# Causal time attention, banded frequency attention and a GELU feed-forward layer

A Trainium2 kernel in Tile, and a series of changes to it. Each change is traced through the code, then its result is given.

`fold` merges the norm scales and biases into the weights and computes a flag; at run time the flag selects `bounded_path`, whose softmax needs no maximum, or `shifted_path`, which subtracts it. `bounded_path` builds a list of groups: all `OverTime` groups, which store to `x1` in DRAM, then runs of eight `OverBands` groups followed by eight `FeedForward` groups that share the `x2` tiles. `run` is a software pipeline over that list: iteration n loads a group eleven places ahead, takes statistics, normalizes, turns and fetches groups a few places ahead, computes scores for group n, and weighs and outputs groups n-1 and n-2. In `run`, tensor, vector, scalar and gpsimd instructions pass through `InOrder` and keep program order on their engine, while the DMAs on `nc.sync` are not wrapped. Tile derives the semaphores from reads, writes and slot releases, and all PSUM tiles of this path share eight one-bank slots under tag `ps`.

## The inputs

The reference program's inputs, by name, type and shape:

~~~text
x: float32 [2, 256, 128, 128]
L0_conv_ln_t_w: float32 [128]
L0_conv_ln_t_b: float32 [128]
L0_conv_t_wi: float32 [384, 128]
L0_conv_t_bi: float32 [384]
L0_conv_t_wo: float32 [128, 128]
L0_conv_t_bo: float32 [128]
L0_conv_ln_f_w: float32 [128]
L0_conv_ln_f_b: float32 [128]
L0_conv_f_wi: float32 [384, 128]
L0_conv_f_bi: float32 [384]
L0_conv_f_wo: float32 [128, 128]
L0_conv_f_bo: float32 [128]
L0_conv_ln_n_w: float32 [128]
L0_conv_ln_n_b: float32 [128]
L0_conv_w1: float32 [512, 128]
L0_conv_b1: float32 [512]
L0_conv_w2: float32 [128, 512]
L0_conv_b2: float32 [128]
~~~

## The kernel

This version passes the check below.

~~~python
import math
from contextlib import ExitStack
from functools import partial
import concourse.bass as bass
import concourse.tile as tile
from concourse import mybir
from concourse.masks import make_identity
from concourse._compat import with_exitstack
F32 = mybir.dt.float32
BF16 = mybir.dt.bfloat16
I32 = mybir.dt.int32
AF = mybir.ActivationFunctionType
ALU = mybir.AluOpType
AX = mybir.AxisListType
PSUM = bass.MemoryType.PSUM
DRAM = bass.MemoryType.DRAM
P = 128
H = 4
D = 32
BAND = 16
EPS = 1e-5
NEG = -1e38
NT = 4
GA = 8
GB = 16
RUN = 32
SAFE = 30.0
LARGE = 1e20
EXP_SET = "natural_log_exp_and_others"
class Consts:
    pass
def load_constants(ctx, tc, x, t_wiT, t_woT, f_wiT, f_woT, w1T, w2T, cols, rows):
    nc = tc.nc
    B, T, FB, C = x.shape
    k = Consts()
    k.NI = w1T.shape[1] // P
    const = ctx.enter_context(tc.tile_pool(name="const", bufs=1))
    k.const = const
    k.cols = const.tile([P, 16], F32, name="cols_sb")
    nc.sync.dma_start(k.cols, cols)
    k.rows = const.tile([P, 3, C], F32, name="rows_sb")
    for i in range(3):
        nc.sync.dma_start(k.rows[:, i, :], rows[i : i + 1, :].partition_broadcast(P).squeeze(1))
    def weight(src, n, name):
        t = const.tile([P, n], F32, name=name)
        nc.scalar.dma_start(t, src)
        return t
    k.wiT = (weight(t_wiT, 3 * C, "t_wiT_sb"), weight(f_wiT, 3 * C, "f_wiT_sb"))
    k.woT = (weight(t_woT, C, "t_woT_sb"), weight(f_woT, C, "f_woT_sb"))
    k.w1T = weight(w1T, k.NI * P, "w1T_sb")
    k.w2T = const.tile([P, k.NI, C], F32, name="w2T_sb")
    nc.scalar.dma_start(k.w2T, w2T.rearrange("(j p) c -> p j c", p=P))
    k.ident = const.tile([P, P], F32, name="ident")
    make_identity(nc, k.ident)
    k.mhalf = const.tile([P, NT], F32, name="mhalf")
    nc.vector.memset(k.mhalf, -0.5)
    dram = ctx.enter_context(tc.tile_pool(name="dram", bufs=1, space=DRAM))
    k.x1 = [dram.tile([T, FB, C], F32, name=f"x1_{b}") for b in range(B)]
    return k
def shifted_path(tc, k, x, out):
    nc = tc.nc
    B, T, FB, C = x.shape
    NI = k.NI
    NC_T = T // P
    scale = 1.0 / math.sqrt(D)
    with ExitStack() as ctx:
        gconst = ctx.enter_context(tc.tile_pool(name="gconst", bufs=1))
        xpool = ctx.enter_context(tc.tile_pool(name="gx", bufs=3))
        work = ctx.enter_context(tc.tile_pool(name="gwork", bufs=3))
        small = ctx.enter_context(tc.tile_pool(name="gsmall", bufs=6))
        ps_s = ctx.enter_context(tc.tile_pool(name="gps_s", bufs=2, space=PSUM))
        ps = ctx.enter_context(tc.tile_pool(name="gps", bufs=4, space=PSUM))
        ident_b = gconst.tile([P, P], BF16, name="ident_b")
        nc.vector.tensor_copy(ident_b, k.ident)
        mask_t = gconst.tile([P, 3, P], BF16, name="mask_t")
        nc.gpsimd.memset(mask_t, 0.0)
        for n in (0, 2):
            nc.gpsimd.affine_select(
                out=mask_t[:, n, :], in_=mask_t[:, n, :], compare_op=ALU.is_ge, fill=NEG, base=0,
                pattern=[[-1, P]], channel_multiplier=1,
            )
        mask_f = gconst.tile([P, NT, P], BF16, name="mask_f")
        nc.gpsimd.memset(mask_f, 0.0)
        for s in (1, -1):
            nc.gpsimd.affine_select(
                out=mask_f, in_=mask_f, compare_op=ALU.is_ge, fill=NEG, base=BAND,
                pattern=[[0, NT], [-s, P]], channel_multiplier=s,
            )
        bqs = []
        for i in (2, 7):
            t = gconst.tile([P, 1], F32, name=f"bqs{i}")
            nc.vector.tensor_scalar_mul(t, k.cols[:, i : i + 1], scale)
            bqs.append(t)
        def col(i):
            return k.cols[:, i : i + 1]
        def norm_transposed(src, w_col, b_col):
            stats = small.tile([P, NT, 6], F32, name="stats")
            mv = small.tile([P, NT, 2], F32, name="mv")
            for i in range(NT):
                nc.vector.bn_stats(stats[:, i, :], src(i))
                nc.vector.bn_aggr(mv[:, i, :], stats[:, i, :])
            rstd = small.tile([P, NT], F32, name="rstd")
            nc.gpsimd.tensor_scalar(rstd, mv[:, :, 1], EPS, None, ALU.add)
            nc.gpsimd.tensor_tensor(rstd, rstd, k.mhalf, ALU.pow)
            xh = work.tile([P, NT, C], F32, name="xh")
            xp = ps.tile([P, NT * P], F32, name="xp", tag="ps")
            for i in range(NT):
                nc.vector.tensor_scalar(
                    xh[:, i, :], src(i), mv[:, i, 0:1], rstd[:, i : i + 1], ALU.subtract, ALU.mult
                )
                nc.tensor.transpose(xp[:, i * P : (i + 1) * P], xh[:, i, :], k.ident)
            xnT = work.tile([P, NT * P], F32, name="xnT")
            nc.scalar.activation(xnT, xp, AF.Identity, bias=col(b_col), scale=col(w_col))
            return xnT
        def attention(src, dst, which, banks, mask, exp_after):
            c0 = 5 * which
            xnT = norm_transposed(src, c0, c0 + 1)
            wi, wo = k.wiT[which], k.woT[which]
            qp = ps.tile([P, NT * P], F32, name="qp", tag="ps")
            nc.tensor.matmul(qp, wi[:, 0:C], xnT, start=True, stop=True)
            qT = work.tile([P, NT * P], F32, name="qT")
            nc.scalar.activation(qT, qp, AF.Identity, bias=bqs[which], scale=scale)
            kp = ps.tile([P, NT * P], F32, name="kp", tag="ps")
            nc.tensor.matmul(kp, wi[:, C : 2 * C], xnT, start=True, stop=True)
            kT = work.tile([P, NT * P], F32, name="kT")
            nc.scalar.activation(kT, kp, AF.Identity, bias=col(c0 + 3), scale=1.0)
            vp = ps.tile([P, NT, C], F32, name="vp", tag="ps")
            for i in range(NT):
                nc.tensor.matmul(
                    vp[:, i], xnT[:, i * P : (i + 1) * P], wi[:, 2 * C : 3 * C], start=True, stop=True
                )
            v = work.tile([P, NT, C], F32, name="v")
            nc.vector.tensor_copy(v, vp)
            pT = {}
            for bi, (rows_, _) in enumerate(banks):
                nb = sum(len(ks) for _, _, ks in rows_)
                nr = len(rows_)
                for hp in range(H // 2):
                    sp = ps_s.tile([P, 2, 512], F32, name="sp")
                    for j in range(2):
                        nc.tensor.matmul(
                            sp[:, j, 0 : nb * P], ident_b, mask.rearrange("p a b -> p (a b)"),
                            start=True, stop=False,
                        )
                    for ri, (qi, n, ks) in enumerate(rows_):
                        for j in range(2):
                            r = slice((2 * hp + j) * D, (2 * hp + j + 1) * D)
                            nc.tensor.matmul(
                                sp[:, j, n * P : (n + len(ks)) * P],
                                qT[r, qi * P : (qi + 1) * P],
                                kT[r, ks[0] * P : (ks[-1] + 1) * P],
                                start=False, stop=(ri == nr - 1),
                            )
                    nmax = small.tile([P, 2, nr], F32, name="nmax")
                    if nr == nb:
                        nc.vector.tensor_reduce(
                            nmax, sp[:, :, 0 : nb * P].rearrange("p j (n k) -> p j n k", k=P),
                            AX.X, ALU.max, negate=True,
                        )
                    else:
                        for ri, (_, n, ks) in enumerate(rows_):
                            nc.vector.tensor_reduce(
                                nmax[:, :, ri : ri + 1], sp[:, :, n * P : (n + len(ks)) * P],
                                AX.X, ALU.max, negate=True,
                            )
                    p = work.tile([P, 2, nb * P], F32, name="p", tag="p")
                    rsum = small.tile([P, 2, nr], F32, name="rsum")
                    for j in range(2):
                        for ri, (_, n, ks) in enumerate(rows_):
                            e = nc.scalar.activation(
                                p[:, j, n * P : (n + len(ks)) * P],
                                sp[:, j, n * P : (n + len(ks)) * P],
                                AF.Exp, bias=nmax[:, j, ri : ri + 1], scale=1.0,
                                accum_out=rsum[:, j, ri : ri + 1],
                            )
                            order_act(e, exp_after)
                            last_exp[0] = e.ins
                    nc.vector.reciprocal(rsum, rsum)
                    if nr == nb:
                        pv = p.rearrange("p j (n k) -> p (j n) k", k=P)
                        nc.gpsimd.tensor_tensor(
                            pv, pv,
                            rsum.rearrange("p j n -> p (j n)").unsqueeze(2).to_broadcast([P, 2 * nb, P]),
                            ALU.mult,
                        )
                    else:
                        for ri, (_, n, ks) in enumerate(rows_):
                            pv = p[:, :, n * P : (n + len(ks)) * P]
                            nc.gpsimd.tensor_tensor(
                                pv, pv, rsum[:, :, ri : ri + 1].to_broadcast([P, 2, len(ks) * P]),
                                ALU.mult,
                            )
                    for j in range(2):
                        tp = ps.tile([P, 512], F32, name="tp", tag="ps")
                        for n in range(nb):
                            nc.tensor.transpose(
                                tp[:, n * P : (n + 1) * P], p[:, j, n * P : (n + 1) * P], k.ident
                            )
                        t = work.tile([P, nb * P], F32, name="pT", tag="pT", bufs=6)
                        if j == 0:
                            nc.vector.tensor_copy(t, tp[:, 0 : nb * P])
                        else:
                            nc.scalar.copy(t, tp[:, 0 : nb * P])
                        pT[bi, 2 * hp + j] = t
            op = ps.tile([P, NT * P], F32, name="op", tag="ps")
            for bi, (_, cols_) in enumerate(banks):
                for c, (ki, n, m, qi) in enumerate(cols_):
                    first = c == 0 or qi >= cols_[c - 1][3] + cols_[c - 1][2]
                    last = c == len(cols_) - 1 or cols_[c + 1][3] >= qi + m
                    for h in range(H):
                        r = slice(h * D, (h + 1) * D)
                        nc.tensor.matmul(
                            op[r, qi * P : (qi + m) * P], v[:, ki, r], pT[bi, h][:, n * P : (n + m) * P],
                            start=first, stop=last,
                        )
            oT = work.tile([P, NT * P], F32, name="oT")
            nc.scalar.activation(oT, op, AF.Identity, bias=col(c0 + 4), scale=1.0)
            yp = ps.tile([P, NT, C], F32, name="yp", tag="ps")
            for i in range(NT):
                nc.tensor.matmul(yp[:, i], oT[:, i * P : (i + 1) * P], wo, start=True, stop=True)
            nc.vector.tensor_tensor(dst, yp, dst, ALU.add)
        last_exp = [None]
        last_gelu = [None]
        def order_act(ins, after):
            if after is not None:
                tc.add_manual_dep(
                    ins.ins, after.name,
                    mybir.DependencyInfo(mybir.DependencyClass.NoSync, mybir.DependencyReason.DATA),
                    reason="activation tables",
                )
        seq_per = NT // NC_T
        banks_t = []
        for s in range(seq_per):
            a = s * NC_T
            banks_t.append(([(a, 0, [a]), (a + 1, 1, [a, a + 1])], [(a, 0, 2, a), (a + 1, 2, 1, a + 1)]))
        for b in range(B):
            xv = x[b].rearrange("(o p) f c -> p o f c", p=P)
            x1v = k.x1[b].rearrange("(o p) f c -> p o f c", p=P)
            for f0 in range(0, FB, GA):
                xt = xpool.tile([P, GA, NC_T, C], F32, name="xt", tag="x")
                for o in range(NC_T):
                    nc.sync.dma_start(xt[:, :, o, :], xv[:, o, f0 : f0 + GA, :])
                for g in range(0, GA, seq_per):
                    cur = xt[:, g : g + seq_per].rearrange("p f o c -> p (f o) c")
                    rd = work.tile([P, NT, C], F32, name="rd")
                    nc.gpsimd.tensor_tensor(
                        rd, cur, k.rows[:, 0:1, :].to_broadcast([P, NT, C]), ALU.add
                    )
                    attention(lambda i: cur[:, i, :], rd, 0, banks_t, mask_t, None)
                    for o in range(NC_T):
                        nc.sync.dma_start(
                            x1v[:, o, f0 + g : f0 + g + seq_per, :],
                            rd.rearrange("p (f o) c -> p f o c", o=NC_T)[:, :, o, :],
                        )
        banks_f = [([(i, i, [i]) for i in range(NT)], [(i, i, 1, i) for i in range(NT)])]
        for b in range(B):
            x1v = k.x1[b].rearrange("t f c -> f t c")
            outv = out[b].rearrange("t f c -> f t c")
            for t0 in range(0, T, GB):
                xt = xpool.tile([P, GB, C], F32, name="xb", tag="x")
                nc.sync.dma_start(xt, x1v[:, t0 : t0 + GB, :])
                x2 = xpool.tile([P, GB, C], F32, name="x2", tag="x2", bufs=2)
                nc.gpsimd.tensor_tensor(
                    x2, xt, k.rows[:, 1:2, :].to_broadcast([P, GB, C]), ALU.add
                )
                after = last_gelu[0]
                for g in range(0, GB, NT):
                    attention(
                        lambda i: xt[:, g + i, :], x2[:, g : g + NT, :], 1, banks_f, mask_f, after
                    )
                after = last_exp[0]
                for g in range(0, GB, NT):
                    cur = x2[:, g : g + NT, :]
                    xnT = norm_transposed(lambda i: cur[:, i, :], 10, 11)
                    hT = work.tile([P, NI, NT * P], F32, name="hT", bufs=2)
                    for j in range(NI):
                        hp_ = ps.tile([P, NT * P], F32, name="hp", tag="ps")
                        nc.tensor.matmul(hp_, k.w1T[:, j * P : (j + 1) * P], xnT, start=True, stop=True)
                        e = nc.scalar.activation(hT[:, j, :], hp_, AF.Gelu, bias=col(12 + j), scale=1.0)
                        order_act(e, after)
                        last_gelu[0] = e.ins
                    res = work.tile([P, NT, C], F32, name="res")
                    nc.gpsimd.tensor_tensor(
                        res, cur, k.rows[:, 2:3, :].to_broadcast([P, NT, C]), ALU.add
                    )
                    zp = ps.tile([P, NT, C], F32, name="zp", tag="ps")
                    for i in range(NT):
                        for j in range(NI):
                            nc.tensor.matmul(
                                zp[:, i], hT[:, j, i * P : (i + 1) * P], k.w2T[:, j, :],
                                start=(j == 0), stop=(j == NI - 1),
                            )
                    nc.vector.tensor_tensor(res, zp, res, ALU.add)
                    nc.sync.dma_start(outv[:, t0 + g : t0 + g + NT, :], res)
def fold(tc, k):
    nc = tc.nc
    const = k.const
    C = P
    scale = 1.0 / math.sqrt(D)
    def col(i):
        return k.cols[:, i : i + 1]
    k.ones = const.tile([P, P], F32, name="ones")
    nc.vector.memset(k.ones, 1.0)
    k.wf, k.wn, k.bq, k.orow = [], [], [], []
    tests = const.tile([P, 6], F32, name="tests")
    with tc.tile_pool(name="foldp", bufs=2) as fp, tc.tile_pool(name="foldps", bufs=1, space=PSUM) as pp:
        for a in range(2):
            c0 = 5 * a
            wi, wo = k.wiT[a], k.woT[a]
            bp = pp.tile([P, 2], F32, name="bp")
            nc.tensor.matmul(bp[:, 0:1], wi[:, 0:C], col(c0 + 1), start=True, stop=True)
            nc.tensor.matmul(bp[:, 1:2], wi[:, 2 * C : 3 * C], col(c0 + 1), start=True, stop=True)
            bq = const.tile([P, 1], F32, name=f"bq{a}")
            nc.vector.tensor_scalar(bq, bp[:, 0:1], col(c0 + 2), scale, ALU.add, ALU.mult)
            bv = fp.tile([P, 1], F32, name="bv")
            nc.vector.tensor_tensor(bv, bp[:, 1:2], col(c0 + 4), ALU.add)
            wf = const.tile([P, 3 * C], F32, name=f"wf{a}")
            nc.vector.tensor_scalar(wf[:, 0:C], wi[:, 0:C], col(c0), scale, ALU.mult, ALU.mult)
            nc.vector.tensor_scalar(wf[:, C : 3 * C], wi[:, C : 3 * C], col(c0), None, ALU.mult)
            wn = const.tile([P, C], F32, name=f"wn{a}")
            nc.vector.tensor_scalar(wn, wo, -1.0, None, ALU.mult)
            bvb = fp.tile([P, P], F32, name="bvb")
            nc.vector.tensor_scalar(bvb, k.ones, bv, None, ALU.mult)
            op = pp.tile([P, C], F32, name="op")
            nc.tensor.matmul(op, bvb, wo, start=True, stop=True)
            orow = const.tile([P, C], F32, name=f"orow{a}")
            nc.vector.tensor_tensor(orow, op, k.rows[:, a, :], ALU.add)
            brp = pp.tile([1, P], F32, name="brp")
            nc.tensor.matmul(brp, bq, k.ident, start=True, stop=True)
            br = fp.tile([1, P], F32, name="br")
            nc.vector.tensor_copy(br, brp)
            gq = pp.tile([P, P], F32, name="gq")
            nc.tensor.matmul(gq, wf[:, 0:C], wf[:, 0:C], start=True, stop=False)
            nc.tensor.matmul(gq, br, br, start=False, stop=True)
            gk = pp.tile([P, P], F32, name="gk")
            nc.tensor.matmul(gk, wf[:, C : 2 * C], wf[:, C : 2 * C], start=True, stop=True)
            gs = fp.tile([P, P], F32, name="gs")
            nc.vector.tensor_copy(gs, gq)
            nc.vector.tensor_tensor(gs, gk, gs, ALU.mult)
            for h in range(H):
                r = slice(h * D, (h + 1) * D)
                nc.vector.tensor_reduce(tests[r, 3 * a : 3 * a + 1], gs[r, r], AX.X, ALU.add)
            for j, w in ((1, wf[:, 2 * C : 3 * C]), (2, wo)):
                sq = fp.tile([P, P], F32, name="sq")
                nc.vector.tensor_tensor(sq, w, w, ALU.mult)
                nc.vector.tensor_reduce(tests[:, 3 * a + j : 3 * a + j + 1], sq, AX.X, ALU.add)
            k.wf.append(wf)
            k.wn.append(wn)
            k.bq.append(bq)
            k.orow.append(orow)
        b1p = pp.tile([P, k.NI], F32, name="b1p")
        for j in range(k.NI):
            nc.tensor.matmul(
                b1p[:, j : j + 1], k.w1T[:, j * P : (j + 1) * P], col(11), start=True, stop=True
            )
        k.b1 = const.tile([P, k.NI], F32, name="b1")
        nc.vector.tensor_tensor(k.b1, b1p, k.cols[:, 12 : 12 + k.NI], ALU.add)
        k.w1f = const.tile([P, k.NI * P], F32, name="w1f")
        nc.vector.tensor_scalar(k.w1f, k.w1T, col(10), None, ALU.mult)
        tp = pp.tile([P, 6], F32, name="tp")
        nc.tensor.matmul(tp, k.ones, tests, start=True, stop=True)
        ok = fp.tile([P, 6], F32, name="ok")
        for a in range(2):
            nc.vector.tensor_scalar(
                ok[:, 3 * a : 3 * a + 1], tp[:, 3 * a : 3 * a + 1], SAFE * SAFE / (C * (C + 1)), None, ALU.is_le
            )
            nc.vector.tensor_scalar(
                ok[:, 3 * a + 1 : 3 * a + 3], tp[:, 3 * a + 1 : 3 * a + 3], LARGE, None, ALU.is_le
            )
        allok = fp.tile([P, 1], F32, name="allok")
        nc.vector.tensor_reduce(allok, ok, AX.X, ALU.min)
        flag = const.tile([P, 1], I32, name="flag")
        nc.vector.tensor_copy(flag, allok)
    return nc.values_load(flag[0:1, 0:1], min_val=0, max_val=1)
def by_rows(t):
    return t.rearrange("p (t i q) -> p i t q", i=NT, q=D)
def by_tile(t):
    return t.rearrange("p (i t q) -> p i t q", i=NT, q=D)
class Group:
    def __init__(self, path, src, dst, before=None, store=None):
        self.path, self.src, self.dst = path, src, dst
        self.before, self.store = before, store
    def load(self):
        if self.before is not None:
            self.before()
    def bias(self):
        pass
    def statistics(self):
        path, vector = self.path, self.path.vector
        self.mv = path.small.tile([P, NT, 2], F32, name="mv", bufs=16)
        stats = path.small.tile([P, NT, 6], F32, name="stats")
        for i in range(NT):
            vector.bn_stats(stats[:, i, :], self.src()[:, i, :])
        for i in range(NT):
            vector.bn_aggr(self.mv[:, i, :], stats[:, i, :])
    def root(self):
        path, gpsimd = self.path, self.path.gpsimd
        self.rstd = path.small.tile([P, NT], F32, name="rstd", bufs=16)
        gpsimd.tensor_scalar(self.rstd, self.mv[:, :, 1], EPS, None, ALU.add)
        gpsimd.tensor_tensor(self.rstd, self.rstd, path.k.mhalf, ALU.pow)
    def normalize(self):
        path, vector = self.path, self.path.vector
        self.xh = path.work.tile([P, NT, P], F32, name="xh", bufs=2)
        for i in range(NT):
            vector.tensor_scalar(
                self.xh[:, i, :], self.src()[:, i, :], self.mv[:, i, 0:1], self.rstd[:, i : i + 1],
                ALU.subtract, ALU.mult,
            )
    def turn(self):
        path = self.path
        z = path.work.tile([P, H, P], F32, name="z", bufs=2)
        path.vector.transpose(
            z.rearrange("p c (t q) -> p c t q", q=D), self.xh.rearrange("p t (c q) -> p c t q", q=D)
        )
        self.turned = path.dram.tile([H, D, NT, P], F32, name="turned")
        for i in range(NT):
            path.nc.sync.dma_start(self.turned[:, :, i, :].rearrange("c a x -> a c x"), z[rows_of(i)])
    def fetch(self):
        path = self.path
        self.xnT = path.work.tile([P, NT * P], F32, name="xnT")
        path.nc.sync.dma_start(self.xnT, self.turned.rearrange("c a i x -> (c a) (i x)"))
    def first_half(self):
        pass
    def first_function(self):
        pass
    def first_mask(self):
        pass
    def second_half(self):
        pass
    def second_function(self):
        pass
    def second_mask(self):
        pass
    def last_sum(self):
        pass
    def queries_keys(self):
        pass
    def take_query(self):
        pass
    def take_key(self):
        pass
    def values(self):
        pass
    def take_values(self):
        pass
    def weigh(self):
        pass
    def invert(self):
        pass
    def divide(self):
        pass
    def output(self):
        pass
    def finish(self):
        pass
class Attention(Group):
    which = None
    def bias(self):
        self.path.gpsimd.tensor_tensor(
            self.dst(), self.src(), self.path.k.orow[self.which].unsqueeze(1).to_broadcast([P, NT, P]), ALU.add
        )
    def queries_keys(self):
        path = self.path
        wf = path.k.wf[self.which]
        self.qp = path.bank([P, NT * P], "qp")
        product(path, self.qp, wf[:, 0:P], self.xnT)
        self.kp = path.bank([P, NT * P], "kp")
        product(path, self.kp, wf[:, P : 2 * P], self.xnT)
    def take_query(self):
        path = self.path
        self.qT = path.work.tile([P, NT * P], F32, name="qT")
        path.scalar.activation(self.qT, self.qp, AF.Identity, bias=path.k.bq[self.which], scale=1.0)
    def take_key(self):
        path = self.path
        self.kT = path.work.tile([P, NT * P], F32, name="kT")
        path.scalar.copy(self.kT, self.kp)
    def values(self):
        path = self.path
        wv = path.k.wf[self.which][:, 2 * P : 3 * P]
        self.vp = path.bank([P, NT, P], "vp")
        for i in range(NT):
            product(path, self.vp[:, i], self.xnT[:, i * P : (i + 1) * P], wv)
    def take_values(self):
        path = self.path
        self.v = path.work.tile([P, NT, P], F32, name="v")
        path.scalar.copy(self.v, self.vp)
    def invert(self):
        path = self.path
        ln = path.work.tile([P, NT * P], F32, name="ln", bufs=2)
        path.scalar.activation(ln, self.rp, AF.Ln)
        self.r0 = path.work.tile([P, NT * P], F32, name="r0", bufs=2)
        path.scalar.activation(self.r0, ln, AF.Exp, scale=-1.0)
    def invert_exactly(self):
        self.r0 = None
        self.r = self.path.work.tile([P, NT * P], F32, name="ln", bufs=2)
        self.path.vector.reciprocal(self.r, self.rp)
    def divide(self):
        path, vector = self.path, self.path.vector
        if self.r0 is None:
            self.oT = path.work.tile([P, NT * P], F32, name="oT", bufs=2)
            u = path.work.tile([P, NT * P], F32, name="u", bufs=2)
            vector.tensor_tensor(by_rows(u), by_tile(self.op), by_tile(self.r), ALU.mult)
            vector.tensor_scalar(self.oT, u, -1.0, None, ALU.mult)
            return
        t = path.work.tile([P, NT * P], F32, name="t", bufs=2)
        vector.tensor_tensor(by_rows(t), by_tile(self.rp), by_tile(self.r0), ALU.mult)
        u = path.work.tile([P, NT * P], F32, name="u", bufs=2)
        vector.tensor_tensor(by_rows(u), by_tile(self.op), by_tile(self.r0), ALU.mult)
        self.oT = path.work.tile([P, NT * P], F32, name="oT", bufs=2)
        vector.scalar_tensor_tensor(self.oT, t, 2.0, u, ALU.subtract, ALU.mult)
    def output(self):
        path = self.path
        self.yp = path.bank([P, NT, P], "yp")
        for i in range(NT):
            product(path, self.yp[:, i], self.oT[:, i * P : (i + 1) * P], path.k.wn[self.which])
    def finish(self):
        self.path.vector.tensor_tensor(self.dst(), self.yp, self.dst(), ALU.add)
        if self.store is not None:
            self.store()
def rows_of(h):
    return slice(h * D, (h + 1) * D)
def product(path, out, weights, x):
    if not path.by_columns:
        path.tensor.matmul(out, weights, x, start=True, stop=True)
        return
    for c in range(P // D):
        path.tensor.matmul(out[rows_of(c)], weights[:, rows_of(c)], x, start=True, stop=True)
class OverTime(Attention):
    which = 0
    W = 3 * P
    def scores(self, s):
        path = self.path
        W, a = self.W, 2 * s * P
        self.sp = [path.bank([P, W], "sp") for h in range(H)]
        for h in range(H):
            r = rows_of(h)
            path.tensor.matmul(
                self.sp[h][:, 0 : 2 * P], self.kT[r, a : a + P], self.qT[r, a : a + 2 * P], start=True, stop=True
            )
        for h in range(H):
            r = rows_of(h)
            path.tensor.matmul(
                self.sp[h][:, 2 * P : W], self.kT[r, a + P : a + 2 * P], self.qT[r, a + P : a + 2 * P],
                start=True, stop=True,
            )
    def weights(self, s):
        path = self.path
        for h in range(H):
            path.scalar.activation(self.p[:, s, h, 0 : self.W], self.sp[h], AF.Exp)
    def mask(self, s):
        path = self.path
        for n in (2, 0):
            blk = self.block(s, n)
            path.gpsimd.affine_select(
                out=blk, in_=blk, compare_op=ALU.is_ge, fill=path.zero, base=0,
                pattern=[[0, H], [1, P]], channel_multiplier=-1,
            )
    def block(self, s, n):
        return self.p[:, s, :, n * P : (n + 1) * P]
    def add(self, engine, s):
        engine.tensor_tensor(self.block(s, 3), self.block(s, 1), self.block(s, 2), ALU.add)
    def first_half(self):
        self.p = self.path.work.tile([P, 2, H, self.W + P], F32, name="pt", tag="p", bufs=2)
        self.scores(0)
    def first_function(self):
        self.weights(0)
    def first_mask(self):
        self.mask(0)
        self.add(self.path.gpsimd, 0)
    def second_half(self):
        self.scores(1)
    def second_function(self):
        self.weights(1)
    def second_mask(self):
        self.mask(1)
    def last_sum(self):
        self.add(self.path.vector, 1)
    def weigh_one(self, op, s):
        path, p, v, W = self.path, self.p, self.v, self.W
        for h in range(H):
            r = rows_of(h)
            path.tensor.matmul(op[r, s, :], v[:, 2 * s, r], p[:, s, h, 0 : 2 * P], start=True, stop=False)
        for h in range(H):
            r = rows_of(h)
            path.tensor.matmul(
                op[r, s, P : 2 * P], v[:, 2 * s + 1, r], p[:, s, h, 2 * P : W], start=False, stop=True
            )
    def weigh(self):
        path = self.path
        op = path.bank([P, 2, 2 * P], "op")
        rp = path.bank([P, 2, 2 * P], "rp")
        self.weigh_one(op, 0)
        sums = self.p.rearrange("p s h (n q) -> p s h n q", q=P)[:, :, :, 0:4:3, :]
        for h in range(H):
            path.tensor.matmul(rp[rows_of(h), :, :], path.k.ones[:, 0:D], sums[:, :, h], start=True, stop=True)
        self.weigh_one(op, 1)
        self.op = op.rearrange("p s q -> p (s q)")
        self.rp = rp.rearrange("p s q -> p (s q)")
class OverBands(Attention):
    which = 1
    by_vector = 1
    def scores(self, heads):
        path = self.path
        self.sp = {h: path.bank([P, NT * P], "sp") for h in heads}
        for i in range(NT):
            c = slice(i * P, (i + 1) * P)
            for h in heads:
                r = rows_of(h)
                path.tensor.matmul(self.sp[h][:, c], self.kT[r, c], self.qT[r, c], start=True, stop=True)
    def first_function(self):
        for h in range(H):
            self.path.scalar.activation(self.p[:, h].rearrange("p i q -> p (i q)"), self.sp[h], AF.Exp)
    def first_mask(self):
        path = self.path
        for h in range(H - self.by_vector):
            blk = self.p[:, h]
            for s in (1, -1):
                path.gpsimd.affine_select(
                    out=blk, in_=blk, compare_op=ALU.is_ge, fill=path.zero, base=BAND,
                    pattern=[[0, NT], [-s, P]], channel_multiplier=s,
                )
    def second_mask(self):
        path = self.path
        for h in range(H - self.by_vector, H):
            blk = self.p[:, h]
            path.vector.tensor_tensor(blk, blk, path.band.unsqueeze(1).to_broadcast([P, NT, P]), ALU.mult)
    def first_half(self):
        self.p = self.path.work.tile([P, H, NT, P], F32, name="pf", tag="p", bufs=2)
        self.scores(range(H))
    def weigh(self):
        path = self.path
        self.rp = path.bank([P, NT * P], "rp")
        for h in range(H):
            path.tensor.matmul(
                self.rp[rows_of(h), :], path.k.ones[:, 0:D], self.p[:, h].rearrange("p i q -> p (i q)"),
                start=True, stop=True,
            )
        self.op = path.bank([P, NT * P], "op")
        for i in range(NT):
            c = slice(i * P, (i + 1) * P)
            for h in range(H):
                r = rows_of(h)
                path.tensor.matmul(self.op[r, c], self.v[:, i, r], self.p[:, h, i, :], start=True, stop=True)
class FeedForward(Group):
    def bias(self):
        path = self.path
        path.gpsimd.tensor_tensor(
            self.dst(), self.src(), path.k.rows[:, 2:3, :].to_broadcast([P, NT, P]), ALU.add
        )
    def hidden(self, js):
        path = self.path
        for j in js:
            self.hp[j] = path.bank([P, NT * P], "hp")
            path.tensor.matmul(self.hp[j], path.k.w1f[:, j * P : (j + 1) * P], self.xnT, start=True, stop=True)
    def gelus(self, js):
        path = self.path
        for j in js:
            path.scalar.activation(
                by_rows(self.hT[:, j, :]), by_tile(self.hp[j]), AF.Gelu,
                bias=path.k.b1[:, j : j + 1], scale=1.0,
            )
    def first_half(self):
        self.hp = {}
        self.hT = self.path.work.tile([P, self.path.k.NI, NT * P], F32, name="hT")
        self.hidden((0, 1))
    def first_function(self):
        self.gelus((0, 1))
    def second_half(self):
        self.hidden((2, 3))
    def second_function(self):
        self.gelus((2, 3))
    def weigh(self):
        path, NI = self.path, self.path.k.NI
        self.zp = path.bank([P, NT, P], "zp")
        for i in range(NT):
            for j in range(NI):
                path.tensor.matmul(
                    self.zp[:, i], self.hT[:, j, i * P : (i + 1) * P], path.k.w2T[:, j, :],
                    start=(j == 0), stop=(j == NI - 1),
                )
    def divide(self):
        self.path.vector.tensor_tensor(self.dst(), self.zp, self.dst(), ALU.add)
        self.store()
class InOrder:
    def __init__(self, tc, engine):
        self.tc, self.engine = tc, engine
    def __getattr__(self, name):
        emit = getattr(self.engine, name)
        def pinned(*args, **kwargs):
            return self.tc.keep_in_program_order(emit(*args, **kwargs))
        return pinned
class BoundedPath:
    def __init__(self, ctx, tc, k):
        self.tc, self.nc, self.k = tc, tc.nc, k
        self.xpool = ctx.enter_context(tc.tile_pool(name="xpool", bufs=3))
        self.work = ctx.enter_context(tc.tile_pool(name="work", bufs=3))
        self.small = ctx.enter_context(tc.tile_pool(name="small", bufs=6))
        self.ps = ctx.enter_context(tc.tile_pool(name="ps", bufs=8, space=PSUM))
        self.tensor, self.vector = InOrder(tc, tc.nc.tensor), InOrder(tc, tc.nc.vector)
        self.scalar, self.gpsimd = InOrder(tc, tc.nc.scalar), InOrder(tc, tc.nc.gpsimd)
        self.dram = ctx.enter_context(tc.tile_pool(name="turns", bufs=3, space=DRAM))
        self.zero = 0.0
        once = ctx.enter_context(tc.tile_pool(name="once", bufs=1))
        self.band = once.tile([P, P], F32, name="band")
        tc.nc.gpsimd.memset(self.band, 1.0)
        for s in (1, -1):
            tc.nc.gpsimd.affine_select(
                out=self.band, in_=self.band, compare_op=ALU.is_ge, fill=0.0, base=BAND,
                pattern=[[-s, P]], channel_multiplier=s,
            )
    def bank(self, shape, name):
        return self.ps.tile(shape, F32, name=name, tag="ps")
    @staticmethod
    def of_times(ap, i, f):
        o = ap.shape[0] // P
        return ap.rearrange("(o t q) f c -> o q t f c", o=o, q=D)[i % o][:, :, f]
    @staticmethod
    def of_bands(ap, a, n):
        return ap[a : a + n].rearrange("t (m q) c -> q (t m) c", q=D)
    def quad(self, held, name, bufs):
        held[name] = self.xpool.tile([P, NT, NT, P], F32, name=name, tag=name, bufs=bufs)
    def groups(self, x, out):
        nc, k = self.nc, self.k
        B, T, FB, C = x.shape
        NC_T = T // P
        for b in range(B):
            for f0 in range(0, FB, GA):
                held = {}
                def load(g, f0=f0, b=b, held=held):
                    if g == 0:
                        self.quad(held, "x", 4)
                    for i in range(2 * g, min(2 * g + 2, NT)):
                        f = f0 + i // NC_T * NT
                        nc.sync.dma_start(held["x"][rows_of(i)], self.of_times(x[b], i, slice(f, f + NT)))
                def store(g, f0=f0, b=b, held=held):
                    for i in range(NT if g % 2 else 0):
                        f = f0 + i // NC_T * NT + g
                        nc.sync.dma_start(
                            self.of_times(k.x1[b], i, slice(f - 1, f + 1)), held["res"][rows_of(i), :, g - 1 : g + 1]
                        )
                def part(name, g, held=held):
                    if name == "res" and name not in held:
                        self.quad(held, "res", 2)
                    return held[name][:, :, g]
                for g in range(NT):
                    yield OverTime(self, partial(part, "x", g), partial(part, "res", g), partial(load, g), partial(store, g))
        for b in range(B):
            for r0 in range(0, T, RUN):
                run = []
                for t0 in range(r0, r0 + RUN, GB):
                    held = {}
                    def load(g, t0=t0, b=b, held=held):
                        if g == 0:
                            self.quad(held, "x", 4)
                            self.quad(held, "x2", 2 * RUN // GB)
                        for i in range(2 * g, min(2 * g + 2, NT)):
                            nc.sync.dma_start(
                                held["x"][rows_of(i)].rearrange("q g t c -> q (g t) c"),
                                self.of_bands(k.x1[b], t0 + NT * i, NT),
                            )
                    def store(g, t0=t0, b=b, held=held):
                        for i in range(NT if g % 2 else 0):
                            nc.sync.dma_start(
                                self.of_bands(out[b], t0 + NT * i + g - 1, 2),
                                held["res"][rows_of(i), g - 1 : g + 1].rearrange("q g t c -> q (g t) c"),
                            )
                    def part(name, g, held=held):
                        if name == "res" and name not in held:
                            self.quad(held, "res", 2)
                        return held[name][:, g]
                    run += [(g, part, load, store) for g in range(NT)]
                for g, part, load, _ in run:
                    yield OverBands(self, partial(part, "x", g), partial(part, "x2", g), partial(load, g))
                for g, part, _, store in run:
                    yield FeedForward(self, partial(part, "x2", g), partial(part, "res", g), None, partial(store, g))
    def run(self, x, out):
        groups = list(self.groups(x, out))
        def do(n, *names):
            if 0 <= n < len(groups):
                for name in names:
                    getattr(groups[n], name)()
        def at(n, kind):
            return 0 <= n < len(groups) and isinstance(groups[n], kind)
        def do_at(n, kind, *names):
            if at(n, kind):
                do(n, *names)
        A = RUN // NT
        self.scalar.preload_act_table_set(EXP_SET)
        for n in range(-11, len(groups) + 2):
            feeds = [at(n - 2 + i, FeedForward) for i in range(5)]
            bands = [at(n - 2 + i, OverBands) for i in range(5)]
            turn = feeds[2] and bands[1]
            self.by_columns = at(n - 1, Attention)
            do(n + 11, "load")
            do_at(n + 4, OverTime, "statistics")
            if bands[2] and feeds[1]:
                self.scalar.preload_act_table_set(EXP_SET)
            do_at(n + 4, FeedForward, "root")
            do(n, "first_half", "first_function", "first_mask")
            if turn:
                do(n, "second_half", "second_function")
            do_at(n + 2, Attention, "fetch")
            do_at(n + 1, FeedForward, "fetch")
            do_at(n + 2, FeedForward, "normalize", "turn")
            do_at(n + 3, Attention, "normalize", "turn")
            do_at(n + 4, OverTime, "root")
            if bands[2]:
                do(n, "second_mask")
            do(n - 1, "weigh")
            do(n - 1, "invert_exactly" if turn else "invert")
            if bands[2] or turn:
                do(n - 2, "output", "finish")
            do(n - 1, "divide")
            do_at(n + 5, FeedForward, "statistics")
            if not turn:
                do(n, "second_half", "second_function")
            if not bands[2]:
                do(n, "second_mask", "bias")
                do_at(n + A, OverBands, "bias")
                if at(n - 1, FeedForward) and at(n - 2, OverBands):
                    do_at(n + A - 1, OverBands, "statistics", "root")
                if not turn:
                    do_at(n + A, OverBands, "statistics", "root")
            do(n + 1, "queries_keys", "take_query", "take_key")
            if not bands[2] and not turn:
                do(n - 2, "output", "finish")
            do(n + 1, "values", "take_values")
            do(n, "last_sum")
def bounded_path(tc, k, x, out):
    with ExitStack() as ctx:
        BoundedPath(ctx, tc, k).run(x, out)
@with_exitstack
def conv_seq_kernel(
    ctx: ExitStack,
    tc: tile.TileContext,
    x: bass.AP,
    t_wiT: bass.AP,
    t_woT: bass.AP,
    f_wiT: bass.AP,
    f_woT: bass.AP,
    w1T: bass.AP,
    w2T: bass.AP,
    cols: bass.AP,
    rows: bass.AP,
    out: bass.AP,
):
    k = load_constants(ctx, tc, x, t_wiT, t_woT, f_wiT, f_woT, w1T, w2T, cols, rows)
    bounded = fold(tc, k)
    with tc.If(bounded > 0) as cmp:
        bounded_path(tc, k, x, out)
    with cmp.Else():
        shifted_path(tc, k, x, out)
def kernel(**inputs):
    import numpy as np
    import concourse.bacc as bacc
    from concourse.bass_utils import run_bass_kernel_spmd
    a = {k.removeprefix("L0_conv_"): np.asarray(v) for k, v in inputs.items()}
    C = a["x"].shape[-1]
    columns = []
    for k in ("t", "f"):
        columns += [a[f"ln_{k}_w"], a[f"ln_{k}_b"], *a[f"{k}_bi"].reshape(3, C)]
    columns += [a["ln_n_w"], a["ln_n_b"], *a["b1"].reshape(-1, C)]
    arrays = {
        "x": a["x"],
        "t_wiT": a["t_wi"].T,
        "t_woT": a["t_wo"].T,
        "f_wiT": a["f_wi"].T,
        "f_woT": a["f_wo"].T,
        "w1T": a["w1"].T,
        "w2T": a["w2"].T,
        "cols": np.stack(columns, axis=1),
        "rows": np.stack([a["t_bo"], a["f_bo"], a["b2"]]),
    }
    arrays = {f"in_{k}": np.ascontiguousarray(v) for k, v in arrays.items()}
    nc = bacc.Bacc("TRN2", target_bir_lowering=False, num_devices=1)
    args = [
        nc.dram_tensor(k, v.shape, mybir.dt.from_np(v.dtype), kind="ExternalInput").ap()
        for k, v in arrays.items()
    ]
    args.append(nc.dram_tensor("out", a["x"].shape, F32, kind="ExternalOutput").ap())
    with tile.TileContext(nc, schedule_with_timeline_sim=True) as tc:
        conv_seq_kernel(tc, *args)
    r = run_bass_kernel_spmd(nc, [arrays], core_ids=[0])
    return r.results[0]["out"]
~~~

## The check

Each version is built for the chip and then run in the instruction-level simulator with its race detector on. The run must end, and the outputs must be finite and agree with the reference within bounds. A version can fail by a data race (a PSUM bank conflict among them), a semaphore race, a deadlock, NaN or inf, wrong values, a read of memory that it has not written, or a refusal by the build. The simulator fills memory that was never written with NaN and refuses most reads of bytes that still belong to an earlier tile. Tile gives a tile its slot at its first write; tiles of one tag take their slots in the order in which the code first writes them, while other ready work may be reordered; a deadlock over slots is found when the kernel is built.

## Change 1, to the kernel above

~~~diff
--- before.py
+++ after.py
@@ -387,7 +387,7 @@
         pass
     def statistics(self):
         path, vector = self.path, self.path.vector
-        self.mv = path.small.tile([P, NT, 2], F32, name="mv", bufs=16)
+        self.mv = path.small.tile([P, NT, 2], F32, name="mv")
         stats = path.small.tile([P, NT, 6], F32, name="stats")
         for i in range(NT):
             vector.bn_stats(stats[:, i, :], self.src()[:, i, :])
@@ -395,7 +395,7 @@
             vector.bn_aggr(self.mv[:, i, :], stats[:, i, :])
     def root(self):
         path, gpsimd = self.path, self.path.gpsimd
-        self.rstd = path.small.tile([P, NT], F32, name="rstd", bufs=16)
+        self.rstd = path.small.tile([P, NT], F32, name="rstd")
         gpsimd.tensor_scalar(self.rstd, self.mv[:, :, 1], EPS, None, ALU.add)
         gpsimd.tensor_tensor(self.rstd, self.rstd, path.k.mhalf, ALU.pow)
     def normalize(self):
@@ -463,9 +463,9 @@
         path = self.path
         wf = path.k.wf[self.which]
         self.qp = path.bank([P, NT * P], "qp")
-        product(path, self.qp, wf[:, 0:P], self.xnT)
+        path.tensor.matmul(self.qp, wf[:, 0:P], self.xnT, start=True, stop=True)
         self.kp = path.bank([P, NT * P], "kp")
-        product(path, self.kp, wf[:, P : 2 * P], self.xnT)
+        path.tensor.matmul(self.kp, wf[:, P : 2 * P], self.xnT, start=True, stop=True)
     def take_query(self):
         path = self.path
         self.qT = path.work.tile([P, NT * P], F32, name="qT")
@@ -479,7 +479,7 @@
         wv = path.k.wf[self.which][:, 2 * P : 3 * P]
         self.vp = path.bank([P, NT, P], "vp")
         for i in range(NT):
-            product(path, self.vp[:, i], self.xnT[:, i * P : (i + 1) * P], wv)
+            path.tensor.matmul(self.vp[:, i], self.xnT[:, i * P : (i + 1) * P], wv, start=True, stop=True)
     def take_values(self):
         path = self.path
         self.v = path.work.tile([P, NT, P], F32, name="v")
@@ -490,18 +490,8 @@
         path.scalar.activation(ln, self.rp, AF.Ln)
         self.r0 = path.work.tile([P, NT * P], F32, name="r0", bufs=2)
         path.scalar.activation(self.r0, ln, AF.Exp, scale=-1.0)
-    def invert_exactly(self):
-        self.r0 = None
-        self.r = self.path.work.tile([P, NT * P], F32, name="ln", bufs=2)
-        self.path.vector.reciprocal(self.r, self.rp)
     def divide(self):
         path, vector = self.path, self.path.vector
-        if self.r0 is None:
-            self.oT = path.work.tile([P, NT * P], F32, name="oT", bufs=2)
-            u = path.work.tile([P, NT * P], F32, name="u", bufs=2)
-            vector.tensor_tensor(by_rows(u), by_tile(self.op), by_tile(self.r), ALU.mult)
-            vector.tensor_scalar(self.oT, u, -1.0, None, ALU.mult)
-            return
         t = path.work.tile([P, NT * P], F32, name="t", bufs=2)
         vector.tensor_tensor(by_rows(t), by_tile(self.rp), by_tile(self.r0), ALU.mult)
         u = path.work.tile([P, NT * P], F32, name="u", bufs=2)
@@ -512,7 +502,9 @@
         path = self.path
         self.yp = path.bank([P, NT, P], "yp")
         for i in range(NT):
-            product(path, self.yp[:, i], self.oT[:, i * P : (i + 1) * P], path.k.wn[self.which])
+            path.tensor.matmul(
+                self.yp[:, i], self.oT[:, i * P : (i + 1) * P], path.k.wn[self.which], start=True, stop=True
+            )
     def finish(self):
         self.path.vector.tensor_tensor(self.dst(), self.yp, self.dst(), ALU.add)
         if self.store is not None:
@@ -769,8 +761,11 @@
                             self.quad(held, "res", 2)
                         return held[name][:, g]
                     run += [(g, part, load, store) for g in range(NT)]
-                for g, part, load, _ in run:
-                    yield OverBands(self, partial(part, "x", g), partial(part, "x2", g), partial(load, g))
+                for i, (g, part, load, _) in enumerate(run):
+                    group = OverBands(self, partial(part, "x", g), partial(part, "x2", g), partial(load, g))
+                    if i == len(run) - 1:
+                        group.by_vector = 2
+                    yield group
                 for g, part, _, store in run:
                     yield FeedForward(self, partial(part, "x2", g), partial(part, "res", g), None, partial(store, g))
     def run(self, x, out):
@@ -781,48 +776,33 @@
                     getattr(groups[n], name)()
         def at(n, kind):
             return 0 <= n < len(groups) and isinstance(groups[n], kind)
-        def do_at(n, kind, *names):
-            if at(n, kind):
-                do(n, *names)
-        A = RUN // NT
         self.scalar.preload_act_table_set(EXP_SET)
         for n in range(-11, len(groups) + 2):
             feeds = [at(n - 2 + i, FeedForward) for i in range(5)]
             bands = [at(n - 2 + i, OverBands) for i in range(5)]
-            turn = feeds[2] and bands[1]
-            self.by_columns = at(n - 1, Attention)
             do(n + 11, "load")
-            do_at(n + 4, OverTime, "statistics")
+            do(n + 4, "statistics")
             if bands[2] and feeds[1]:
                 self.scalar.preload_act_table_set(EXP_SET)
-            do_at(n + 4, FeedForward, "root")
             do(n, "first_half", "first_function", "first_mask")
-            if turn:
-                do(n, "second_half", "second_function")
-            do_at(n + 2, Attention, "fetch")
-            do_at(n + 1, FeedForward, "fetch")
-            do_at(n + 2, FeedForward, "normalize", "turn")
-            do_at(n + 3, Attention, "normalize", "turn")
-            do_at(n + 4, OverTime, "root")
+            do(n + 2, "fetch")
+            do(n + 3, "normalize", "turn")
+            do(n + 4, "root")
             if bands[2]:
                 do(n, "second_mask")
             do(n - 1, "weigh")
-            do(n - 1, "invert_exactly" if turn else "invert")
-            if bands[2] or turn:
+            if not feeds[1]:
+                do(n - 1, "invert")
+            if bands[2]:
                 do(n - 2, "output", "finish")
             do(n - 1, "divide")
-            do_at(n + 5, FeedForward, "statistics")
-            if not turn:
-                do(n, "second_half", "second_function")
+            do(n, "second_half", "second_function")
             if not bands[2]:
                 do(n, "second_mask", "bias")
-                do_at(n + A, OverBands, "bias")
-                if at(n - 1, FeedForward) and at(n - 2, OverBands):
-                    do_at(n + A - 1, OverBands, "statistics", "root")
-                if not turn:
-                    do_at(n + A, OverBands, "statistics", "root")
+                if at(n + RUN // NT, OverBands):
+                    do(n + RUN // NT, "bias")
             do(n + 1, "queries_keys", "take_query", "take_key")
-            if not bands[2] and not turn:
+            if not bands[2]:
                 do(n - 2, "output", "finish")
             do(n + 1, "values", "take_values")
             do(n, "last_sum")
~~~

The change simplifies the schedule in `run`, drops `invert_exactly` and the split products, cuts `mv` and `rstd` to six slots, and masks two heads on the vector engine in each run's last band group. Two things are to be checked: whether `finish` has written `x2` before `FeedForward` `statistics` reads it, and whether six slots hold every `mv` and `rstd` live until `normalize`.

A run yields eight `OverBands` and then eight `FeedForward` groups from one `run` list, so `FeedForward` m reads the `x2` part that `OverBands` m-8 fills. `do(n - 2, "output", "finish")` stands under both outcomes of `bands[2]`, so `finish` of m-8 is emitted in iteration m-6. `do(n + 4, "statistics")` emits the `bn_stats` of m in iteration m-4. Both go through `path.vector`, which keeps program order, and the read is a tracked dependence on the write. `x2` is written two iterations earlier.

`mv` of group m is written in iteration m-4, read by `root` there, and read last by `normalize` in iteration m-3. `rstd` is written by `root` in iteration m-4, after `normalize` of m-1, and read in m-3. Each iteration makes one of each, so in code order at most two `mv` and one `rstd` are live. The seventh `mv`, of group m+6, is first written in iteration m+2, five iterations after the first was read last. Six slots hold.

With `by_vector` 2, gpsimd masks heads 0 and 1 and vector heads 2 and 3, all before `weigh`.

Verdict: it passes the check.

Result: the version passed the check.

## Change 2, on top of change 1

~~~diff
--- before.py
+++ after.py
@@ -511,12 +511,6 @@
             self.store()
 def rows_of(h):
     return slice(h * D, (h + 1) * D)
-def product(path, out, weights, x):
-    if not path.by_columns:
-        path.tensor.matmul(out, weights, x, start=True, stop=True)
-        return
-    for c in range(P // D):
-        path.tensor.matmul(out[rows_of(c)], weights[:, rows_of(c)], x, start=True, stop=True)
 class OverTime(Attention):
     which = 0
     W = 3 * P
@@ -567,25 +561,23 @@
         self.mask(1)
     def last_sum(self):
         self.add(self.path.vector, 1)
-    def weigh_one(self, op, s):
-        path, p, v, W = self.path, self.p, self.v, self.W
-        for h in range(H):
-            r = rows_of(h)
-            path.tensor.matmul(op[r, s, :], v[:, 2 * s, r], p[:, s, h, 0 : 2 * P], start=True, stop=False)
-        for h in range(H):
-            r = rows_of(h)
-            path.tensor.matmul(
-                op[r, s, P : 2 * P], v[:, 2 * s + 1, r], p[:, s, h, 2 * P : W], start=False, stop=True
-            )
     def weigh(self):
         path = self.path
-        op = path.bank([P, 2, 2 * P], "op")
+        p, v, W = self.p, self.v, self.W
         rp = path.bank([P, 2, 2 * P], "rp")
-        self.weigh_one(op, 0)
-        sums = self.p.rearrange("p s h (n q) -> p s h n q", q=P)[:, :, :, 0:4:3, :]
+        sums = p.rearrange("p s h (n q) -> p s h n q", q=P)[:, :, :, 0:4:3, :]
         for h in range(H):
             path.tensor.matmul(rp[rows_of(h), :, :], path.k.ones[:, 0:D], sums[:, :, h], start=True, stop=True)
-        self.weigh_one(op, 1)
+        op = path.bank([P, 2, 2 * P], "op")
+        for s in range(2):
+            for h in range(H):
+                r = rows_of(h)
+                path.tensor.matmul(op[r, s, :], v[:, 2 * s, r], p[:, s, h, 0 : 2 * P], start=True, stop=False)
+            for h in range(H):
+                r = rows_of(h)
+                path.tensor.matmul(
+                    op[r, s, P : 2 * P], v[:, 2 * s + 1, r], p[:, s, h, 2 * P : W], start=False, stop=True
+                )
         self.op = op.rearrange("p s q -> p (s q)")
         self.rp = rp.rearrange("p s q -> p (s q)")
 class OverBands(Attention):
@@ -718,12 +710,11 @@
         for b in range(B):
             for f0 in range(0, FB, GA):
                 held = {}
-                def load(g, f0=f0, b=b, held=held):
-                    if g == 0:
-                        self.quad(held, "x", 4)
-                    for i in range(2 * g, min(2 * g + 2, NT)):
-                        f = f0 + i // NC_T * NT
-                        nc.sync.dma_start(held["x"][rows_of(i)], self.of_times(x[b], i, slice(f, f + NT)))
+                def load(i, f0=f0, b=b, held=held):
+                    if i == 0:
+                        self.quad(held, "x", 3)
+                    f = f0 + i // NC_T * NT
+                    nc.sync.dma_start(held["x"][rows_of(i)], self.of_times(x[b], i, slice(f, f + NT)))
                 def store(g, f0=f0, b=b, held=held):
                     for i in range(NT if g % 2 else 0):
                         f = f0 + i // NC_T * NT + g
@@ -741,15 +732,13 @@
                 run = []
                 for t0 in range(r0, r0 + RUN, GB):
                     held = {}
-                    def load(g, t0=t0, b=b, held=held):
-                        if g == 0:
-                            self.quad(held, "x", 4)
+                    def load(i, t0=t0, b=b, held=held):
+                        if i == 0:
+                            self.quad(held, "x", 3)
                             self.quad(held, "x2", 2 * RUN // GB)
-                        for i in range(2 * g, min(2 * g + 2, NT)):
-                            nc.sync.dma_start(
-                                held["x"][rows_of(i)].rearrange("q g t c -> q (g t) c"),
-                                self.of_bands(k.x1[b], t0 + NT * i, NT),
-                            )
+                        nc.sync.dma_start(
+                            held["x"][rows_of(i)].rearrange("q g t c -> q (g t) c"), self.of_bands(k.x1[b], t0 + NT * i, NT)
+                        )
                     def store(g, t0=t0, b=b, held=held):
                         for i in range(NT if g % 2 else 0):
                             nc.sync.dma_start(
@@ -777,10 +766,10 @@
         def at(n, kind):
             return 0 <= n < len(groups) and isinstance(groups[n], kind)
         self.scalar.preload_act_table_set(EXP_SET)
-        for n in range(-11, len(groups) + 2):
+        for n in range(-10, len(groups) + 2):
             feeds = [at(n - 2 + i, FeedForward) for i in range(5)]
             bands = [at(n - 2 + i, OverBands) for i in range(5)]
-            do(n + 11, "load")
+            do(n + 10, "load")
             do(n + 4, "statistics")
             if bands[2] and feeds[1]:
                 self.scalar.preload_act_table_set(EXP_SET)
~~~

The change loads one quarter of `x` per group, starting ten groups ahead, gives `x` three slots, and issues the `rp` matmuls of `OverTime.weigh` before those of `op`. Two things are to be checked: whether all four quarters of `x` are loaded before the early `OverBands` `bias` reads them, and whether three slots of `x` suffice while `OverTime` `bias` still reads the oldest.

`load` now writes only `held["x"][rows_of(i)]`, 32 partitions, and `do(n + 10, "load")` emits it ten iterations ahead. For a band quad starting at group k, quarters 0 to 3 are emitted in iterations k-10, k-9, k-8 and k-7. `do(n + RUN // NT, "bias")` emits the `bias` of group k in iteration k-8, and its source `held[name][:, g]` covers all 128 partitions. Partitions 96 to 127 have no write before that read. Nothing makes the read wait; the fourth DMA is instead ordered behind it. At the first band quad those bytes still belong to the `x` quad that held the slot before, so the read is refused. A chip would add stale rows into `x2`.

`OverTime` quad q is read last by `bias` of q+3 in iteration q+3, and quad q+12 asks for its slot in iteration q+2. Until that release `statistics` reaches group q+7 and the early `bias` group q+11, so nothing needs quad q+12, and unwrapped sync DMAs may pass the waiting load. Three slots suffice; the missing quarter decides.

Verdict: it reads memory that it has not written, or goes out of bounds.

Result: the version read memory that it had not written, or went out of bounds.

~~~text
RuntimeError: Attempt to read data for sbuf tensor x_14880 (id: 1894) accessed memory that's potentially conflicting with
  - x_13398 (line 705, id: 1708)
~~~

## Change 3, on top of change 1

~~~diff
--- before.py
+++ after.py
@@ -511,12 +511,6 @@
             self.store()
 def rows_of(h):
     return slice(h * D, (h + 1) * D)
-def product(path, out, weights, x):
-    if not path.by_columns:
-        path.tensor.matmul(out, weights, x, start=True, stop=True)
-        return
-    for c in range(P // D):
-        path.tensor.matmul(out[rows_of(c)], weights[:, rows_of(c)], x, start=True, stop=True)
 class OverTime(Attention):
     which = 0
     W = 3 * P
@@ -567,25 +561,23 @@
         self.mask(1)
     def last_sum(self):
         self.add(self.path.vector, 1)
-    def weigh_one(self, op, s):
-        path, p, v, W = self.path, self.p, self.v, self.W
-        for h in range(H):
-            r = rows_of(h)
-            path.tensor.matmul(op[r, s, :], v[:, 2 * s, r], p[:, s, h, 0 : 2 * P], start=True, stop=False)
-        for h in range(H):
-            r = rows_of(h)
-            path.tensor.matmul(
-                op[r, s, P : 2 * P], v[:, 2 * s + 1, r], p[:, s, h, 2 * P : W], start=False, stop=True
-            )
     def weigh(self):
         path = self.path
-        op = path.bank([P, 2, 2 * P], "op")
+        p, v, W = self.p, self.v, self.W
         rp = path.bank([P, 2, 2 * P], "rp")
-        self.weigh_one(op, 0)
-        sums = self.p.rearrange("p s h (n q) -> p s h n q", q=P)[:, :, :, 0:4:3, :]
+        sums = p.rearrange("p s h (n q) -> p s h n q", q=P)[:, :, :, 0:4:3, :]
         for h in range(H):
             path.tensor.matmul(rp[rows_of(h), :, :], path.k.ones[:, 0:D], sums[:, :, h], start=True, stop=True)
-        self.weigh_one(op, 1)
+        op = path.bank([P, 2, 2 * P], "op")
+        for s in range(2):
+            for h in range(H):
+                r = rows_of(h)
+                path.tensor.matmul(op[r, s, :], v[:, 2 * s, r], p[:, s, h, 0 : 2 * P], start=True, stop=False)
+            for h in range(H):
+                r = rows_of(h)
+                path.tensor.matmul(
+                    op[r, s, P : 2 * P], v[:, 2 * s + 1, r], p[:, s, h, 2 * P : W], start=False, stop=True
+                )
         self.op = op.rearrange("p s q -> p (s q)")
         self.rp = rp.rearrange("p s q -> p (s q)")
 class OverBands(Attention):
@@ -776,6 +768,10 @@
                     getattr(groups[n], name)()
         def at(n, kind):
             return 0 <= n < len(groups) and isinstance(groups[n], kind)
+        def do_at(n, kind, *names):
+            if at(n, kind):
+                do(n, *names)
+        A = RUN // NT
         self.scalar.preload_act_table_set(EXP_SET)
         for n in range(-11, len(groups) + 2):
             feeds = [at(n - 2 + i, FeedForward) for i in range(5)]
~~~

The change inlines `weigh_one` into `OverTime.weigh` with the `rp` matmuls ahead of all `op` matmuls, removes `product`, and adds unused `do_at` and `A`. Two things are to be checked: whether both halves' sums in `p` are written before `rp` reads them without a cycle of waits, and whether each `start=True` into the bank of `op` leaves unfinished sums there intact.

For group n, `weights`, `mask` and the gpsimd `add` fill half 0 of `p` in iteration n; `weights`, `mask` and the vector `add` of `last_sum` fill half 1 there. `do(n - 1, "weigh")` reads them in iteration n+1, so every writer stands earlier in the code. Of the vector instructions ahead of `last_sum`, `divide` of n-1 and `finish` of n-2 use banks, and these are filled earlier in iteration n. `divide` reads `rp` and `op` before `second_half` takes four banks, so in code order at most four of eight are in use. Every wait points backward in a program order that `InOrder` keeps, so no cycle forms.

`op` is 512 F32 columns, one bank. By the Trainium skill's PSUM page, a group's first matmul clears written-bits over its bank in the quadrants it writes, and leaves data alone. Each head owns one quadrant. Half 1 starts after both matmuls of half 0, whose columns 0 to 255 are complete and not written again. Its second matmul adds into columns 384 to 511, where its first has just set the bits. `rp` lies in another bank.

Verdict: it passes the check.

Result: the version passed the check.
